# A change to a kernel

A Trainium2 kernel in raw Bass. Each change is traced through the code before it is run; then its result is given, and at the end why.

## The inputs

From the reference program:

~~~python
kernel_name = 'mk_seq_postln_d1_jaxref_r4_7e9052'
~~~

The reference program's inputs, by name, type and shape:

~~~text
L0_attn_x: float32 [8, 1024, 256]
L0_attn_Wq: float32 [256, 256]
L0_attn_bq: float32 [256]
L0_attn_Wk: float32 [256, 256]
L0_attn_bk: float32 [256]
L0_attn_Wv: float32 [256, 256]
L0_attn_bv: float32 [256]
L0_attn_Wo: float32 [256, 256]
L0_attn_bo: float32 [256]
L0_attn_gamma: float32 [256]
L0_attn_beta: float32 [256]
L0_ffn_w_gate: float32 [704, 256]
L0_ffn_w_up: float32 [704, 256]
L0_ffn_w_down: float32 [256, 704]
~~~

## The kernel

This version passes the check below. Parts that the changes do not touch are left out, as marked.

~~~python
from contextlib import ExitStack
import concourse.bass as bass
from concourse import mybir
F32 = mybir.dt.float32
F32R = mybir.dt.float32r
F16 = mybir.dt.float16
BF16 = mybir.dt.bfloat16
U16 = mybir.dt.uint16
U32 = mybir.dt.uint32
I32 = mybir.dt.int32
ALU = mybir.AluOpType
ACT = mybir.ActivationFunctionType
AX = mybir.AxisListType
P = 128
BLK = 16
HD = 16
EPS_K = 1e-6
EPS_LN = 1e-5
# ... lines 19 to 23 left out
def after(eng, sem, count):
    if not (isinstance(count, int) and count <= 0):
        eng.wait_ge(sem, count)
def build(nc, x, Wq, bq, Wk, bk, Wv, bv, Wo, bo, gamma, beta, w_gate, w_up, w_down, out):
    B, S, D = x.shape
    I = w_gate.shape[0]
    KT = D // P
# ... lines 31 to 36 stand in the diff
    VB, VC = VW // BLK, 8
    DB, IB = D // BLK, I // BLK
# ... lines 39 to 43 left out
    with ExitStack() as ctx:
        def sb(name, shape, dt=F32):
            return ctx.enter_context(nc.sbuf_tensor(name, shape, dt))
        def sem(name):
            return ctx.enter_context(nc.semaphore(name))
        resid = sb("resid", [P, T, DB, BLK])
        ident = sb("ident", [P, P])
        actT_hi = sb("actT_hi", [P, 2048], F32R)
        actT_lo = sb("actT_lo", [P, 2048], F32R)
        wkv_hi, wkv_lo = (sb(f"wkv_{n}", [P, KT, 2 * D], F32R) for n in ("hi", "lo"))
        wq_hi, wq_lo = (sb(f"wq_{n}", [P, KT, D], F32R) for n in ("hi", "lo"))
        wo_sb = sb("wo_sb", [P, KT, D])
# ... lines 56 to 68 stand in the diff
            at[0] += words
# ... lines 70 to 78 stand in the diff
        mo = take(KT * D).rearrange("p (m d) -> p m d", m=KT)
        qexp = take(2 * 512).rearrange("p (s n) -> p s n", s=2)
        qrelu = take(2 * 512).rearrange("p (s n) -> p s n", s=2)
        qfT = take(KT * S).rearrange("p (m n) -> p m n", m=KT)
        at_y1 = at[0]
# ... lines 84 to 99 stand in the diff
        vq = take(VW).rearrange("p (s n) -> p s n", s=2)
        va = take(2 * VC * P).rearrange("p (s n) -> p s n", s=2)
        gact = take(2 * IH).rearrange("p (s n) -> p s n", s=2)
# ... lines 103 to 109 left out
        NW = 2 * I * D // P + D * I // P
# ... lines 111 to 113 left out
        wkv_st = scratch[:, o:o + KT * 2 * D].rearrange("p (k n) -> p k n", k=KT)
        wq_st = scratch[:, o + 1024:o + 1024 + KT * D].rearrange("p (k n) -> p k n", k=KT)
        wsmall = 4 * [None]
# ... lines 117 to 122 stand in the diff
            return a.rearrange("p (g e) -> p g e", e=BLK)
        def each(a):
            return a.unsqueeze(2).broadcast_to([P, a.shape[1], BLK])
        xT_hi, xT_lo = (a[:, :].rearrange("p (k n) -> p k n", k=KT) for a in (actT_hi, actT_lo))
        vT_hi, vT_lo = (a[:, :].rearrange("p (s c n) -> p s c n", s=2, c=VC) for a in (actT_hi, actT_lo))
        def f32(a):
            return a.bitcast(F32)
        ps = [ctx.enter_context(nc.psum_tensor(f"bank{i}", [P, 512], F32)) for i in range(8)]
        consts_in, watt_in, wffn_in = sem("consts_in"), sem("watt_in"), sem("wffn_in")
        consts_set, small_set = sem("consts_set"), sem("small_set")
        watt_hi, watt_lo = sem("watt_hi"), sem("watt_lo")
        w_amax, w_nudged, w_scale_s, w_scaled, w_f16, w_half, w_rounded, w_deq, mask_s = (
            sem(n) for n in ("w_amax", "w_nudged", "w_scales", "w_scaled", "w_f16", "w_half", "w_rounded", "w_deq", "mask"))
# ... lines 136 to 154 stand in the diff
        vT_ps, vT_hi_s, vT_lo_s = sem("vT_ps"), sem("vT_hi"), sem("vT_lo")
        gu_ps, g_act, h_s = sem("gu_ps"), sem("g_act"), sem("h_done")
        dn_ps, r3_s, st3_s, mv3_s, ve3_s, rstd3_s, nmean3_s, nmr3_s, ob_s = (
            sem(n) for n in ("dn_ps", "r3_done", "st3_done", "mv3_done", "ve3_done", "rstd3_done", "nmean3_done",
# ... lines 159 to 161 left out
        DW = KT * I
        CH = [(0, DW), (DW, DW + 6 * D), (DW + 6 * D, NW)]
        WG = []
# ... lines 165 to 172 left out
        W_BANKS = (2, 3, 6, 7)
# ... lines 174 to 177 left out
        def there(t):
            return not isinstance(t, int) or 0 <= t < T
        def joint(n):
            return there(n) or there(n - 3)
# ... lines 182 to 191 left out
        def _(sp):
# ... lines 193 to 215 left out
            with sp.Fori(0, B) as b:
                t0 = b * TPB
                for r in range(NP):
                    sp.wait_ge(ob_s, t0 + (2 * r + 2))
                    sp.dma_start(out_rows[bass.ds(b * P, P), r * 2 * D:(r + 1) * 2 * D],
                                 ob[:, r % 2, :, :].rearrange("p j d -> p (j d)")).then_inc(stored[r % 2], 16)
            for i in range(2):
# ... lines 223 to 232 stand in the diff
            def x_transpose(t0, r):
                for j in (2 * r, 2 * r + 1):
# ... lines 235 to 237 left out
                    for k in range(KT):
                        last = nc.tensor.transpose(ps[j % 2][:, k * P:(k + 1) * P], xin[:, j, k * P:(k + 1) * P],
                                                   ident[:, :])
                    last.then_inc(xT_ps, 1)
# ... lines 242 to 251 stand in the diff
                    after(pe, kvt_s, t0)
# ... lines 253 to 259 stand in the diff
            def q_project(t0, g):
                for m in range(KT):
# ... lines 262 to 276 left out
            def attend(t0, r):
                for j in (2 * r, 2 * r + 1):
                    if j == 0:
                        pe.wait_ge(mo_sb, t0 + TPB)
                    if j % HALF == 0:
# ... lines 282 to 315 stand in the diff
                for i, c in enumerate(cols):
                    last = nc.tensor.transpose(ps[W_BANKS[g % 4]][:, i * P:(i + 1) * P], wa[:, c:c + P], ident[:, :])
                last.then_inc(wT_ps, 1)
            pe.wait_ge(wT_lo, len(WG))
            with pe.Fori(1, B) as b:
                batch(b * TPB)
            batch(T, new=False)
# ... lines 323 to 330 stand in the diff
                    last = split_product(ps[2 * half + w][:, 0:IH], lambda k: (vT_hi[:, s, k, :], vT_lo[:, s, k, :]),
                                         lambda k: (wgu_hi[:, k, c], wgu_lo[:, k, c]), KT)
                last.then_inc(gu_ps, 1)
            def turn(n, s):
# ... lines 335 to 337 left out
                for c in range(c0, c1):
                    last = nc.tensor.transpose(ps[4 + c // 4][:, (c % 4) * P:(c % 4 + 1) * P],
# ... lines 340 to 346 stand in the diff
                split_product(ps[6 + s][:, 0:D],
# ... lines 348 to 361 stand in the diff
                step(t, t % 4)
# ... lines 363 to 385 stand in the diff
                nc.scalar.activation(wqn[:, a:b], halves(wy[:, a:b]), ACT.Copy, scale=F16_ONE).then_inc(w_f16, 1)
            def x_high(t0, r):
                for j in (2 * r, 2 * r + 1):
                    act.wait_ge(xT_ps, t0 + (j + 1))
                    nc.scalar.activation(xT_hi[:, :, j * P:(j + 1) * P],
# ... lines 391 to 462 stand in the diff
                nc.scalar.activation(hi, wg_view(g), ACT.Copy).then_inc(wT_hi, 1)
# ... lines 464 to 487 left out
            def ln3_apply(t, n):
                s = n % 2
                act.wait_ge(nmr3_s, t + 1)
                if s == 0:
                    after(act, stored[n // 2], (t - n) * 4)
                nc.scalar.activation(ob[:, n // 2, s, :], r3[:, s, :], ACT.Identity, scale=rstd3[:, s:s + 1],
                                     bias=nmr3[:, s:s + 1]).then_inc(ob_s, 1)
            def step(t, n):
# ... lines 496 to 499 left out
                if joint(t + 2):
# ... lines 501 to 508 stand in the diff
            for t in range(8):
                step(t, t % 4)
# ... lines 511 to 529 stand in the diff
                dve.wait_ge(sem_sn, v)
                nc.vector.reciprocal(inv_, sn_).then_inc(sem_sc, 1)
            def half_up(q, sem_half, sem_round, v):
                nc.vector.tensor_scalar(q, q, ROUND_HALF, None, ALU.add).then_inc(sem_half, 1)
                dve.wait_ge(sem_half, v)
                nc.vector.tensor_scalar(q, q, ROUND_MASK, None, ALU.bitwise_and).then_inc(sem_round, 1)
            def w_scales(c):
                g = slice(CH[c][0] // BLK, CH[c][1] // BLK)
                dve.wait_ge(wffn_in, 5 * 16)
                nc.vector.tensor_reduce(wam[:, g], blocks(wraw[:, CH[c][0]:CH[c][1]]), AX.X, ALU.max,
                                        apply_absolute_value=True).then_inc(w_amax, 1)
                dve.wait_ge(w_amax, c + 1)
                scales_of(wam[:, g], wsn[:, g], ws14[:, g], winv[:, g], w_nudged, w_scale_s, c + 1)
            def w_round(c):
                dve.wait_ge(w_f16, c + 1)
                half_up(wqn[:, CH[c][0]:CH[c][1]].bitcast(U16), w_half, w_rounded, c + 1)
            def x_low(t0, r):
                for j in (2 * r, 2 * r + 1):
                    c = slice(j * P, (j + 1) * P)
# ... lines 549 to 562 stand in the diff
                nc.vector.scalar_tensor_tensor(out=kf[:, r % 2, :], in0=kexp.rearrange("p j c -> p (j c)"), scalar=1.0,
                                               in1=krelu.rearrange("p j c -> p (j c)"), op0=ALU.min,
# ... lines 565 to 584 stand in the diff
                                               in0=qexp[:, u % 2, :], scalar=1.0, in1=qrelu[:, u % 2, :],
                                               op0=ALU.min, op1=ALU.add).then_inc(q_feat, 2)
            def ln1_stats(t0, r):
                v = t0 + (2 * r + 2)
                for jj in range(2):
                    j = 2 * r + jj
# ... lines 591 to 597 stand in the diff
                    nc.vector.bn_stats(st1[:, jj, :], y1[:, r % 2, jj, :]).then_inc(st1_s, 1)
                dve.wait_ge(st1_s, v)
# ... lines 600 to 611 stand in the diff
                for jj in range(2):
                    nc.vector.bn_stats(st2[:, jj, :], w1[:, r % 2, jj, :]).then_inc(st2_s, 1)
                dve.wait_ge(st2_s, v)
# ... lines 615 to 675 stand in the diff
                dve.wait_ge(wT_hi, g + 1)
                nc.vector.tensor_tensor(lo, wg_view(g), f32(hi), ALU.subtract).then_inc(wT_lo, 1)
# ... lines 678 to 714 left out
            def residual(t, s):
                dve.wait_ge(dn_ps, t + 1)
                after(dve, ob_s, t - 1)
                nc.vector.tensor_tensor(r3[:, s, :].unsqueeze(1), ps[6 + s][:, 0:D].unsqueeze(1),
                                        x1(t).rearrange("p t g e -> p t (g e)"), ALU.add).then_inc(r3_s, 1)
            def ln3_stats(t, s):
                dve.wait_ge(r3_s, t + 1)
                nc.vector.bn_stats(st3[:, s, :], r3[:, s, :]).then_inc(st3_s, 1)
            def ln3_mean(t, s):
                dve.wait_ge(st3_s, t + 1)
                nc.vector.nop(nofuse=True)
                nc.vector.bn_aggr(mv3[:, s, :], st3[:, s, :]).then_inc(mv3_s, 1)
            def ln3_var(t, s):
                dve.wait_ge(mv3_s, t + 1)
# ... lines 729 to 749 stand in the diff
                    gated(t, s, 1)
# ... lines 751 to 763 left out
                step(t, t % 4)
# ... lines 765 to 771 stand in the diff
            nc.gpsimd.memset(ident[:, :], 0.0).then_inc(consts_set, 1)
# ... lines 773 to 779 left out
            nc.gpsimd.affine_select(out=hm, in_=hm, compare_op=ALU.is_ge, fill=0.0, base=0,
                                    pattern=[[-HD, P // HD], [0, HD]], channel_multiplier=1).then_inc(mask_s, 1)
# ... lines 782 to 790 stand in the diff
                nc.gpsimd.tensor_tensor(blocks(wy[:, a:b]), blocks(wraw[:, a:b]), each(winv[:, a // BLK:b // BLK]),
                                        ALU.mult).then_inc(w_scaled, 1)
            def w_deq_chunk(c):
                a, b = CH[c]
                pool.wait_ge(w_rounded, c + 1)
                nc.gpsimd.tensor_tensor(blocks(wa[:, a:b]), blocks(wqn[:, a:b]), each(ws14[:, a // BLK:b // BLK]),
                                        ALU.mult).then_inc(w_deq, 1)
# ... lines 798 to 834 stand in the diff
            batch(T, new=False)
            nc.gpsimd.drain().then_inc(phase_a, 1)
            pool.wait_ge(phase_a, 4)
            def over_scales(n, s):
                pool.wait_ge(scale_s, n + 1)
                after(pool, f16_s, n - 1)
                if there(n - 3):
                    last = nc.gpsimd.tensor_tensor(blocks(vy[:, s, D:VW]), blocks(h[:, 1 - s, :]), each(inv[:, s, DB:VB]),
# ... lines 843 to 854 left out
            def ln3_root(t, s):
                pool.wait_ge(ve3_s, t + 1)
                nc.gpsimd.tensor_tensor(rstd3[:, s:s + 1], ve3[:, s:s + 1], mhalf[:, :], ALU.pow).then_inc(rstd3_s, 1)
                nc.gpsimd.tensor_tensor(nmean3[:, s:s + 1], mv3[:, s, 0:1], mone[:, :], ALU.mult).then_inc(nmean3_s, 1)
                pool.wait_ge(rstd3_s, t + 1)
                pool.wait_ge(nmean3_s, t + 1)
                nc.gpsimd.tensor_tensor(nmr3[:, s:s + 1], nmean3[:, s:s + 1], rstd3[:, s:s + 1],
                                        ALU.mult).then_inc(nmr3_s, 1)
# ... lines 863 to 870 stand in the diff
                over_scales(n, n)
# ... lines 872 to 874 left out
                step(t, t % 4)
# ... lines 876 to 882 stand in the diff
def kernel(**inputs):
# ... lines 884 to 898 left out
~~~

## The check

Each version is built for the chip and then run in the instruction-level simulator with its race detector on. The run must end, and the outputs must be finite and agree with the reference within bounds. A version can fail by a data race, a semaphore race, a deadlock, NaN or inf, wrong values, a read of memory that it has not written, or a refusal by the build. The simulator fills memory that was never written with NaN and refuses most reads of bytes that still belong to an earlier tile.

## Change 1, to the kernel above

~~~diff
--- before.py
+++ after.py
@@ -31,6 +31,7 @@
     TPB = S // P
     T = B * TPB
     HALF = TPB // 2
+    STEPS = 6
     NP = TPB // 2
     IH = I // 2
     VW = D + I
@@ -56,13 +57,11 @@
         wgu_hi, wgu_lo = (sb(f"wgu_{n}", [P, KT, 2 * I], F32R) for n in ("hi", "lo"))
         wd_hi, wd_lo = (sb(f"wd_{n}", [P, HC, D], F32R) for n in ("hi", "lo"))
         headmask = sb("headmask", [P, P])
-        bkv_b = sb("bkv_b", [P, 2 * D])
+        rows = sb("rows", [2, 3 * D + P], F32R)
         bq_c = sb("bq_c", [P, KT])
-        bo_b, gamma_b, cb_b = (sb(n, [P, D]) for n in ("bo_b", "gamma_b", "cb_b"))
+        gamma_b, beta_b = (sb(n, [P, D]) for n in ("gamma_b", "beta_b"))
         mhalf = sb("mhalf", [P, 1])
         mone = sb("mone", [P, 1])
-        eps_k = sb("eps_k", [P, 1])
-        eps_ln = sb("eps_ln", [P, 1])
         arena = sb("arena", [P, 18200])
         at = [0]
         def take(words):
@@ -70,9 +69,10 @@
             assert at[0] <= 18200, at[0]
             return arena[:, at[0] - words:at[0]]
         xin = take(TPB * D).rearrange("p (j d) -> p j d", d=D)
-        kvb = take(3 * 2 * 2 * D).rearrange("p (r j c) -> p r j c", r=3, j=2)
+        vb = take(3 * 2 * D).rearrange("p (r j c) -> p r j c", r=3, j=2)
         kexp = take(2 * D).rearrange("p (j c) -> p j c", j=2)
         krelu = take(2 * D).rearrange("p (j c) -> p j c", j=2)
+        ksq = take(2 * D)
         kf = take(2 * 2 * D).rearrange("p (s n) -> p s n", s=2)
         khat = take(2 * 2 * D).rearrange("p (s j c) -> p s j c", s=2, j=2)
         kvt = take(KT * P).rearrange("p (m d) -> p m d", m=KT)
@@ -84,16 +84,12 @@
         y1 = take(2 * 2 * D).rearrange("p (s j d) -> p s j d", s=2, j=2)
         z1 = take(2 * D).rearrange("p (j d) -> p j d", j=2)
         w1 = take(2 * 2 * D).rearrange("p (s j d) -> p s j d", s=2, j=2)
-        xbo = take(TPB * D).rearrange("p (j d) -> p j d", d=D)
-        ssq = take(32)
-        klog = take(32)
-        kseed = take(32)
-        ku, kv_ = take(32), take(32)
-        knorm = take(64).rearrange("p (s n) -> p s n", s=2)
+        xbeta = take(TPB * D).rearrange("p (j d) -> p j d", d=D)
+        ssq, kse = take(32), take(32)
+        knorm = take(32)
         st1, st2 = (take(12).rearrange("p (j n) -> p j n", j=2) for _ in range(2))
         mv1, mv2 = (take(4).rearrange("p (j n) -> p j n", j=2) for _ in range(2))
-        log1, seed1, u1, v1, rstd1, nmr1 = (take(2) for _ in range(6))
-        log2, seed2, u2, v2, rstd2 = (take(2) for _ in range(5))
+        ve1, rstd1, nmr1, ve2, rstd2, nmr2 = (take(2) for _ in range(6))
         at[0] = 0
         am, sn, s14, inv = (take(2 * VB).rearrange("p (s n) -> p s n", s=2) for _ in range(4))
         vy = take(2 * VW).rearrange("p (s n) -> p s n", s=2)
@@ -117,6 +113,8 @@
         for i in range(4):
             wsmall[i] = arena[:, at_y1 + i * 264:at_y1 + (i + 1) * 264]
         wam, wsn, ws14, winv = wsmall
+        rows_st = w1.rearrange("p s j d -> p (s j d)")[0:2, 0:3 * D + P]
+        rows_hi = actT_lo[0:2, 0:3 * D + P]
         def halves(y):
             return y.bitcast(BF16).rearrange("p (n two) -> p n two", two=2)[:, :, 1]
         def blocks(a):
@@ -136,19 +134,17 @@
         wT_ps, wT_hi, wT_lo = sem("wT_ps"), sem("wT_hi"), sem("wT_lo")
         x_in = [sem(f"x_in{i}") for i in range(2)]
         xT_ps, xT_hi_s, xT_lo_s = sem("xT_ps"), sem("xT_hi_done"), sem("xT_lo_done")
-        kv_ps, kv_biased, k_act, k_feat, k_sq, k_ssq, k_seed, k_u, k_v, k_norm, k_hat, kv_acc = (
-            sem(n) for n in ("kv_ps", "kv_biased", "k_act", "k_feat", "k_sq", "k_ssq", "k_seed", "k_u", "k_v",
-                             "k_norm", "k_hat", "kv_acc"))
+        rows_in, rows_st_s, rows_hi_s, rows_lo_s, rows_s = sem("rows_in"), sem("rows_whole"), sem("rows_hi"), sem("rows_lo"), sem("rows_done")
+        kv_ps, v_s, k_act, k_feat, k_sq, k_ssq, k_se, k_norm, k_hat, kv_acc = (
+            sem(n) for n in ("kv_ps", "v_copied", "k_act", "k_feat", "k_sq", "k_ssq", "k_eps", "k_norm", "k_hat", "kv_acc"))
         kvt_s, mo_ps, mo_sb = sem("kvt_done"), sem("mo_ps"), sem("mo_sb")
         q_ps, q_act, q_feat = sem("q_ps"), sem("q_act"), sem("q_feat")
         x_plus = sem("x_plus")
-        o_ps, y1_s, st1_s, mv1_s, log1_s, seed1_s, u1_s, v1_s, rstd1_s, nmr1_s, z1_s, zg_s, zx_s, w1_s = (
-            sem(n) for n in ("o_ps", "y1_done", "st1_done", "mv1_done", "log1_done", "seed1_done", "u1_done", "v1_done",
-                             "rstd1_done", "nmr1_done", "z1_done", "zg_done", "zx_done", "w1_done"))
-        st2_s, mv2_s, log2_s, seed2_s, u2_s, v2_s, rstd2_s, x1_s = (
-            sem(n) for n in ("st2_done", "mv2_done", "log2_done", "seed2_done", "u2_done", "v2_done", "rstd2_done",
-                             "x1_done"))
-        klog_s = sem("klog_done")
+        o_ps, y1_s, st1_s, mv1_s, ve1_s, rstd1_s, nmr1_s, z1_s, zg_s, w1_s = (
+            sem(n) for n in ("o_ps", "y1_done", "st1_done", "mv1_done", "ve1_done", "rstd1_done", "nmr1_done", "z1_done",
+                             "zg_done", "w1_done"))
+        st2_s, mv2_s, ve2_s, rstd2_s, nmr2_s, x1_s = (
+            sem(n) for n in ("st2_done", "mv2_done", "ve2_done", "rstd2_done", "nmr2_done", "x1_done"))
         phase_a = sem("phase_a")
         am_s, sn_s, scale_s, scaled, f16_s, half_s, round_s, deq_s, pad_s = (
             sem(n) for n in ("amax", "nudged", "scales", "scaled", "f16", "half", "rounded", "dequantised", "pad"))
@@ -223,10 +219,10 @@
                 sp.wait_ge(stored[i], 16 * T // 4)
         @block.tensor
         def _(pe):
-            def split_product(dst, stat, mov, n):
+            def split_product(dst, stat, mov, n, begun=False):
                 for k in range(n):
                     (sh, sl), (mh, ml) = stat(k), mov(k)
-                    nc.tensor.matmul(dst, sl, mh, start=(k == 0), stop=False)
+                    nc.tensor.matmul(dst, sl, mh, start=(k == 0 and not begun), stop=False)
                     nc.tensor.matmul(dst, sh, ml, start=False, stop=False)
                     last = nc.tensor.matmul(dst, sh, mh, start=False, stop=(k == n - 1))
                 return last
@@ -242,10 +238,12 @@
             def kv_project(t0, r):
                 for j in (2 * r, 2 * r + 1):
                     pe.wait_ge(xT_lo_s, t0 + (j + 1))
-                    after(pe, kv_biased, t0 + (j - 1))
+                    after(pe, k_act, t0 + 2 * r)
+                    after(pe, v_s, t0 + 2 * r)
                     c = slice(j * P, (j + 1) * P)
+                    nc.tensor.matmul(ps[2 + j % 2][:, :], rows[:, 3 * D:], rows[:, 0:2 * D], start=True, stop=False)
                     split_product(ps[2 + j % 2][:, :], lambda k: (xT_hi[:, k, c], xT_lo[:, k, c]),
-                                  lambda k: (wkv_hi[:, k, :], wkv_lo[:, k, :]), KT).then_inc(kv_ps, 1)
+                                  lambda k: (wkv_hi[:, k, :], wkv_lo[:, k, :]), KT, begun=True).then_inc(kv_ps, 1)
             def kv_accumulate(t0, r):
                 pe.wait_ge(k_hat, t0 + (2 * r + 2))
                 if r == 0:
@@ -253,7 +251,7 @@
                 for jj in range(2):
                     j = 2 * r + jj
                     for m in range(KT):
-                        last = nc.tensor.matmul(ps[4 + m][:, 0:P], kvb[:, r % 3, jj, D + m * P:D + (m + 1) * P],
+                        last = nc.tensor.matmul(ps[4 + m][:, 0:P], vb[:, r % 3, jj, m * P:(m + 1) * P],
                                                 khat[:, r % 2, jj, m * P:(m + 1) * P],
                                                 start=(j == 0), stop=(j == TPB - 1))
                     last.then_inc(kv_acc, 1)
@@ -282,34 +280,35 @@
                         pe.wait_ge(q_feat, t0 + (HALF * (j // HALF + 1)))
                     if j >= 2:
                         pe.wait_ge(y1_s, t0 + (j - 1))
+                    nc.tensor.matmul(ps[6 + j % 2][:, 0:D], rows[:, 3 * D:], rows[:, 2 * D:3 * D], start=True, stop=False)
                     for m in range(KT):
                         last = nc.tensor.matmul(ps[6 + j % 2][:, 0:D], qfT[:, m, j * P:(j + 1) * P], mo[:, m, :],
-                                                start=(m == 0), stop=(m == KT - 1))
+                                                start=False, stop=(m == KT - 1))
                     last.then_inc(o_ps, 1)
             def batch(t0, new=True, old=True):
                 if new:
                     x_transpose(t0, 0)
                     x_transpose(t0, 1)
-                for r in range(NP):
-                    if old:
-                        attend(t0 - TPB, r)
-                    if new:
-                        kv_project(t0, r)
-                        if r < 2:
-                            x_transpose(t0, r + 2)
-                        else:
-                            kv_accumulate(t0, r - 2)
+                for s in range(STEPS):
+                    if new and s < NP:
+                        kv_project(t0, s)
+                    if new and s < 2:
+                        x_transpose(t0, s + 2)
+                    if old and s < NP:
+                        attend(t0 - TPB, s)
+                    if new and s >= NP:
+                        q_project(t0, s - NP)
+                    if new and s >= 2:
+                        kv_accumulate(t0, s - 2)
                 if new:
-                    q_project(t0, 0)
-                    kv_accumulate(t0, 2)
-                    q_project(t0, 1)
-                    kv_accumulate(t0, 3)
                     kv_out(t0)
             pe.wait_ge(consts_set, 2)
-            pe.wait_ge(watt_lo, 3)
+            pe.wait_ge(watt_lo, 2)
+            pe.wait_ge(rows_s, 2)
             batch(0, old=False)
             pe.wait_ge(w_deq, len(CH))
-            pe.wait_ge(kv_biased, TPB)
+            pe.wait_ge(k_act, TPB)
+            pe.wait_ge(v_s, TPB)
             pe.wait_ge(mo_sb, TPB)
             for g, (cols, _, _) in enumerate(WG):
                 after(pe, wT_lo, g - 3)
@@ -323,8 +322,6 @@
             nc.tensor.drain().then_inc(phase_a, 1)
             pe.wait_ge(phase_a, 4)
             def gate_up(t, s, half):
-                if half == 0:
-                    pe.wait_ge(vT_lo_s, t + 1)
                 after(pe, h_s, 2 * t + (half - 1))
                 for w in range(2):
                     c = slice(w * I + half * IH, w * I + (half + 1) * IH)
@@ -340,7 +337,6 @@
                                                va[:, s, c * P:(c + 1) * P], ident[:, :])
                 last.then_inc(vT_ps, 1)
             def down(t, s):
-                pe.wait_ge(vT_lo_s, t + 4)
                 after(pe, r3_s, t - 1)
                 rows = [min(P, I - k * P) for k in range(HC)]
                 js = (s + 1) % 2
@@ -348,14 +344,16 @@
                               lambda k: (vT_hi[0:rows[k], js, XC + k, :], vT_lo[0:rows[k], js, XC + k, :]),
                               lambda k: (wd_hi[0:rows[k], k, :], wd_lo[0:rows[k], k, :]), HC).then_inc(dn_ps, 1)
             def step(t, n):
+                if joint(t):
+                    pe.wait_ge(vT_lo_s, t + 1)
                 if there(t):
                     gate_up(t, n % 2, 0)
                 if joint(t + 1):
                     turn(t + 1, (n + 1) % 2)
                 if there(t):
                     gate_up(t, n % 2, 1)
-                if there(t - 2):
-                    down(t - 2, n % 2)
+                if there(t - 3):
+                    down(t - 3, (n + 1) % 2)
             pe.wait_ge(pad_s, 1)
             turn(0, 0)
             for t in range(8):
@@ -363,23 +361,23 @@
             with pe.Fori(2, T // 4 - 1) as i:
                 for n in range(4):
                     step(i * 4 + n, n)
-            for t in range(T - 4, T + 3):
+            for t in range(T - 4, T + 4):
                 step(t, t % 4)
         @block.scalar
         def _(act):
-            act.dma_start(bkv_b[:, 0:D], bk.partition_broadcast(P)).then_inc(consts_in, 16)
-            act.dma_start(bkv_b[:, D:2 * D], bv.partition_broadcast(P)).then_inc(consts_in, 16)
+            for i, row in enumerate((bk, bv, bo)):
+                act.dma_start(rows_st[:, i * D:(i + 1) * D], row.partition_broadcast(2)).then_inc(rows_in, 16)
+            act.dma_start(beta_b[:, :], beta.partition_broadcast(P)).then_inc(consts_in, 16)
             act.dma_start(bq_c[:, :], bq.rearrange("(m p) -> p m", p=P), allow_slow_non_contiguous=True).then_inc(consts_in, 16)
             act.dma_start(wo_sb[:, :, :], Wo.rearrange("(k p) n -> p k n", p=P)).then_inc(consts_in, 16)
-            act.dma_start(bo_b[:, :], bo.partition_broadcast(P)).then_inc(consts_in, 16)
             act.dma_start(gamma_b[:, :], gamma.partition_broadcast(P)).then_inc(consts_in, 16)
-            act.dma_start(cb_b[:, :], beta.partition_broadcast(P)).then_inc(consts_in, 16)
-            nc.scalar.preload_act_table_set("natural_log_exp_and_others")
+            nc.scalar.preload_act_table_set("exp_and_others")
             act.wait_ge(watt_in, 48)
             nc.scalar.activation(wkv_hi[:, :, :], wkv_st, ACT.Copy).then_inc(watt_hi, 1)
             nc.scalar.activation(wq_hi[:, :, :], wq_st, ACT.Copy).then_inc(watt_hi, 1)
-            act.wait_ge(consts_in, 7 * 16)
-            act.wait_ge(small_set, 4)
+            act.wait_ge(rows_st_s, 1)
+            nc.scalar.activation(rows_hi, rows_st, ACT.Copy).then_inc(rows_hi_s, 1)
+            act.wait_ge(consts_in, 4 * 16)
             def w_f16_chunk(c):
                 a, b = CH[c]
                 act.wait_ge(w_scaled, c + 1)
@@ -391,72 +389,55 @@
                                          ps[j % 2][:, 0:D].rearrange("p (k n) -> p k n", k=KT),
                                          ACT.Copy).then_inc(xT_hi_s, 1)
             def k_maps(t0, r):
-                act.wait_ge(kv_biased, t0 + (2 * r + 2))
-                nc.scalar.activation(kexp, kvb[:, r % 3, :, 0:D], ACT.Exp)
-                nc.scalar.activation(krelu, kvb[:, r % 3, :, 0:D], ACT.Relu).then_inc(k_act, 2)
+                for jj in range(2):
+                    act.wait_ge(kv_ps, t0 + (2 * r + jj + 1))
+                    nc.scalar.activation(kexp[:, jj, :], ps[2 + jj][:, 0:D], ACT.Exp)
+                    nc.scalar.activation(krelu[:, jj, :], ps[2 + jj][:, 0:D], ACT.Relu).then_inc(k_act, 1)
             def k_squares(t0, r):
                 act.wait_ge(k_feat, t0 + (2 * r + 2))
-                nc.scalar.activation(kexp.rearrange("p j c -> p (j c)"), kf[:, r % 2, :], ACT.Square).then_inc(k_sq, 2)
-            def k_seeds(t0, r):
-                act.wait_ge(k_ssq, t0 + (2 * r + 2))
-                nc.scalar.activation(klog, ssq, ACT.Ln, bias=eps_k[:, :]).then_inc(klog_s, 2)
-                act.wait_ge(klog_s, t0 + (2 * r + 2))
-                nc.scalar.activation(kseed, klog, ACT.Exp, scale=-0.5).then_inc(k_seed, 2)
+                nc.scalar.activation(ksq, kf[:, r % 2, :], ACT.Square).then_inc(k_sq, 2)
             def q_maps(t0, u):
                 act.wait_ge(q_ps, t0 + (2 * (u + 1)))
                 after(act, q_feat, t0 + (2 * (u - 1)))
                 b = bq_c[:, u % KT:u % KT + 1]
                 nc.scalar.activation(qexp[:, u % 2, :], ps[6 + u % 2][:, :], ACT.Exp, bias=b)
                 nc.scalar.activation(qrelu[:, u % 2, :], ps[6 + u % 2][:, :], ACT.Relu, bias=b).then_inc(q_act, 2)
-            def ln_seed(t0, r, mv, eps, log, seed, s_mv, s_log, s_seed):
-                act.wait_ge(s_mv, t0 + (2 * r + 2))
-                nc.scalar.activation(log, mv[:, :, 1], ACT.Ln, bias=eps[:, :]).then_inc(s_log, 2)
-                act.wait_ge(s_log, t0 + (2 * r + 2))
-                nc.scalar.activation(seed, log, ACT.Exp, scale=-0.5).then_inc(s_seed, 2)
-            def ln1_seed(t0, r):
-                ln_seed(t0, r, mv1, eps_k, log1, seed1, mv1_s, log1_s, seed1_s)
-            def ln2_seed(t0, r):
-                ln_seed(t0, r, mv2, eps_ln, log2, seed2, mv2_s, log2_s, seed2_s)
             def ln1_apply(t0, r):
                 act.wait_ge(nmr1_s, t0 + (2 * r + 2))
                 for jj in range(2):
                     last = nc.scalar.activation(z1[:, jj, :], y1[:, r % 2, jj, :], ACT.Identity,
                                                 scale=rstd1[:, jj:jj + 1], bias=nmr1[:, jj:jj + 1])
                 last.then_inc(z1_s, 2)
+            def ln2_apply(t0, r):
+                act.wait_ge(nmr2_s, t0 + (2 * r + 2))
+                for jj in range(2):
+                    nc.scalar.activation(resid[:, bass.ds(t0 + (2 * r + jj), 1), :, :].rearrange("p t g e -> p (t g e)"),
+                                         w1[:, r % 2, jj, :], ACT.Identity, scale=rstd2[:, jj:jj + 1],
+                                         bias=nmr2[:, jj:jj + 1]).then_inc(x1_s, 1)
             def batch(t0, new=True, old=True, weights=False):
                 u0 = t0 - TPB
                 if new:
                     x_high(t0, 0)
                     x_high(t0, 1)
-                for r in range(NP):
-                    if old:
-                        ln1_seed(u0, r)
-                    if new:
-                        k_maps(t0, r)
-                        if r < 2:
-                            x_high(t0, r + 2)
-                    if old and r > 0:
-                        ln2_seed(u0, r - 1)
-                    if old:
-                        ln1_apply(u0, r)
-                    if new and r == 3:
-                        q_maps(t0, 0)
-                    if new:
-                        k_squares(t0, r)
-                    if new and r == 3:
-                        q_maps(t0, 1)
-                    if new:
-                        k_seeds(t0, r)
-                    if weights and r > 0:
-                        w_f16_chunk(r - 1)
+                for s in range(STEPS):
+                    if old and 0 <= s - 1 < NP:
+                        ln1_apply(u0, s - 1)
+                    if new and s < 2:
+                        x_high(t0, s + 2)
+                    if new and s < NP:
+                        k_maps(t0, s)
+                        k_squares(t0, s)
+                    if new and s >= NP:
+                        q_maps(t0, 2 * (s - NP))
+                        q_maps(t0, 2 * (s - NP) + 1)
+                    if old and s >= 2:
+                        ln2_apply(u0, s - 2)
+                    if weights and 0 <= s - 1 < len(CH):
+                        w_f16_chunk(s - 1)
                 if new:
-                    q_maps(t0, 2)
-                    q_maps(t0, 3)
                     for m in range(KT):
                         act.wait_ge(mo_ps, t0 + (4 * (m + 1)))
                         nc.scalar.activation(mo[:, m, :], ps[6 + m][:, 0:D], ACT.Copy).then_inc(mo_sb, 4)
-                if old:
-                    ln2_seed(u0, NP - 1)
             batch(0, old=False, weights=True)
             for g, (_, hi, _) in enumerate(WG):
                 act.wait_ge(wT_ps, g + 1)
@@ -501,8 +482,8 @@
                     to_f16(t + 2, n % 2)
                 if there(t):
                     silu(t, 1)
-                if there(t - 3):
-                    ln3_apply(t - 3, (n + 1) % 4)
+                if there(t - 4):
+                    ln3_apply(t - 4, n)
             to_f16(0, 0)
             to_f16(1, 1)
             high(0, 0)
@@ -511,19 +492,27 @@
             with act.Fori(2, T // 4 - 1) as i:
                 for n in range(4):
                     step(i * 4 + n, n)
-            for t in range(T - 4, T + 3):
+            for t in range(T - 4, T + 4):
                 step(t, t % 4)
         @block.vector
         def _(dve):
             nc.vector.memset(mhalf[:, :], -0.5).then_inc(small_set, 1)
             nc.vector.memset(mone[:, :], -1.0).then_inc(small_set, 1)
-            nc.vector.memset(eps_k[:, :], EPS_K).then_inc(small_set, 1)
-            nc.vector.memset(eps_ln[:, :], EPS_LN).then_inc(small_set, 1)
+            nc.vector.memset(rows_st[:, 3 * D:], 1.0).then_inc(small_set, 1)
             for i, (lo, hi, st) in enumerate(((wkv_lo, wkv_hi, wkv_st), (wq_lo, wq_hi, wq_st))):
                 dve.wait_ge(watt_hi, i + 1)
                 nc.vector.tensor_tensor(lo[:, :, :], st, f32(hi[:, :, :]), ALU.subtract).then_inc(watt_lo, 1)
-            dve.wait_ge(consts_in, 7 * 16)
-            nc.vector.tensor_tensor(cb_b[:, :], cb_b[:, :], bo_b[:, :], ALU.subtract).then_inc(watt_lo, 1)
+            dve.wait_ge(rows_in, 3 * 16)
+            dve.wait_ge(consts_in, 4 * 16)
+            dve.wait_ge(small_set, 3)
+            nc.vector.tensor_tensor(rows_st[:, 2 * D:3 * D], rows_st[:, 2 * D:3 * D], beta_b[0:2, :],
+                                    ALU.subtract).then_inc(rows_st_s, 1)
+            dve.wait_ge(rows_hi_s, 1)
+            nc.vector.tensor_tensor(rows[:, 0:3 * D], rows_st[:, 0:3 * D], f32(rows_hi[:, 0:3 * D]),
+                                    ALU.subtract).then_inc(rows_lo_s, 1)
+            nc.vector.tensor_copy(rows[:, 3 * D:], f32(rows_hi[:, 3 * D:])).then_inc(rows_s, 1)
+            dve.wait_ge(rows_lo_s, 1)
+            nc.vector.tensor_copy(rows[0:1, 0:3 * D], f32(rows_hi[0:1, 0:3 * D])).then_inc(rows_s, 1)
             def scales_of(a, sn_, s14_, inv_, sem_sn, sem_sc, v):
                 nc.vector.tensor_scalar(sn_, a, NUDGE / 6.0, SCALE_MIN * NUDGE, ALU.mult, ALU.max).then_inc(sem_sn, 1)
                 nc.vector.tensor_scalar(s14_, a, 1.0 / 6.0 / F16_ONE, SCALE_MIN / F16_ONE, ALU.mult, ALU.max)
@@ -549,14 +538,12 @@
                     dve.wait_ge(xT_hi_s, t0 + (j + 1))
                     nc.vector.tensor_tensor(xT_lo[:, :, c], ps[j % 2][:, 0:D].rearrange("p (k n) -> p k n", k=KT),
                                             f32(xT_hi[:, :, c]), ALU.subtract).then_inc(xT_lo_s, 1)
-            def kv_bias(t0, r):
+            def v_copy(t0, r):
                 if r == 3:
                     dve.wait_ge(kv_acc, t0 + 2)
                 for jj in range(2):
-                    j = 2 * r + jj
-                    dve.wait_ge(kv_ps, t0 + (j + 1))
-                    nc.vector.tensor_tensor(kvb[:, r % 3, jj, :], ps[2 + j % 2][:, :], bkv_b[:, :],
-                                            ALU.add).then_inc(kv_biased, 1)
+                    dve.wait_ge(kv_ps, t0 + (2 * r + jj + 1))
+                    nc.vector.tensor_copy(vb[:, r % 3, jj, :], ps[2 + jj][:, D:2 * D]).then_inc(v_s, 1)
             def k_features(t0, r):
                 dve.wait_ge(k_act, t0 + (2 * r + 2))
                 after(dve, k_hat, t0 + (2 * r - 2))
@@ -565,20 +552,10 @@
                                                op1=ALU.add).then_inc(k_feat, 2)
             def k_sums(t0, r):
                 dve.wait_ge(k_sq, t0 + (2 * r + 2))
-                nc.vector.tensor_reduce(ssq, kexp.rearrange("p j (g e) -> p (j g) e", e=HD), AX.X,
-                                        ALU.add).then_inc(k_ssq, 2)
-            def root(v, eps, seed, var, a, b, dst, s_seed, s_a, s_b, s_dst):
-                dve.wait_ge(s_seed, v)
-                nc.vector.scalar_tensor_tensor(out=a, in0=var, scalar=eps, in1=seed, op0=ALU.add,
-                                               op1=ALU.mult).then_inc(s_a, 2)
-                dve.wait_ge(s_a, v)
-                nc.vector.scalar_tensor_tensor(out=b, in0=a, scalar=-0.5, in1=seed, op0=ALU.mult,
-                                               op1=ALU.mult).then_inc(s_b, 2)
-                dve.wait_ge(s_b, v)
-                nc.vector.scalar_tensor_tensor(out=dst, in0=b, scalar=1.5, in1=seed, op0=ALU.add,
-                                               op1=ALU.mult).then_inc(s_dst, 2)
-            def k_norms(t0, r):
-                root(t0 + (2 * r + 2), EPS_K, kseed, ssq, ku, kv_, knorm[:, r % 2, :], k_seed, k_u, k_v, k_norm)
+                nc.vector.tensor_reduce(ssq, ksq.rearrange("p (g e) -> p g e", e=HD), AX.X, ALU.add).then_inc(k_ssq, 2)
+                dve.wait_ge(k_ssq, t0 + (2 * r + 2))
+                after(dve, k_norm, t0 + 2 * r)
+                nc.vector.tensor_scalar(kse, ssq, EPS_K, None, ALU.add).then_inc(k_se, 2)
             def q_features(t0, u):
                 dve.wait_ge(q_act, t0 + (2 * (u + 1)))
                 nc.vector.scalar_tensor_tensor(out=qfT[:, u % KT, (u // KT) * 512:(u // KT + 1) * 512],
@@ -591,7 +568,7 @@
                     dve.wait_ge(o_ps, t0 + (j + 1))
                     if jj == 0:
                         dve.wait_ge(x_plus, v)
-                    nc.vector.tensor_tensor(y1[:, r % 2, jj, :], ps[6 + j % 2][:, 0:D], xbo[:, j, :],
+                    nc.vector.tensor_tensor(y1[:, r % 2, jj, :], ps[6 + j % 2][:, 0:D], xbeta[:, j, :],
                                             ALU.add).then_inc(y1_s, 1)
                 dve.wait_ge(y1_s, v)
                 for jj in range(2):
@@ -600,12 +577,13 @@
                 nc.vector.nop(nofuse=True)
                 for jj in range(2):
                     nc.vector.bn_aggr(mv1[:, jj, :], st1[:, jj, :]).then_inc(mv1_s, 1)
-            def ln1_norm(t0, r):
-                v = t0 + (2 * r + 2)
-                root(v, EPS_K, seed1, mv1[:, :, 1], u1, v1, rstd1, seed1_s, u1_s, v1_s, rstd1_s)
-                dve.wait_ge(rstd1_s, v)
-                nc.vector.scalar_tensor_tensor(out=nmr1, in0=mv1[:, :, 0], scalar=-1.0, in1=rstd1, op0=ALU.mult,
-                                               op1=ALU.mult).then_inc(nmr1_s, 2)
+            def add_eps(t0, r, mv, eps, ve, s_mv, s_ve):
+                dve.wait_ge(s_mv, t0 + (2 * r + 2))
+                nc.vector.tensor_scalar(ve, mv[:, :, 1], eps, None, ALU.add).then_inc(s_ve, 2)
+            def shift(t0, r, mv, rstd, nmr, s_rstd, s_nmr):
+                dve.wait_ge(s_rstd, t0 + (2 * r + 2))
+                nc.vector.scalar_tensor_tensor(out=nmr, in0=mv[:, :, 0], scalar=-1.0, in1=rstd, op0=ALU.mult,
+                                               op1=ALU.mult).then_inc(s_nmr, 2)
             def ln2_stats(t0, r):
                 v = t0 + (2 * r + 2)
                 dve.wait_ge(w1_s, v)
@@ -615,61 +593,44 @@
                 nc.vector.nop(nofuse=True)
                 for jj in range(2):
                     nc.vector.bn_aggr(mv2[:, jj, :], st2[:, jj, :]).then_inc(mv2_s, 1)
-            def ln2_apply(t0, r):
-                v = t0 + (2 * r + 2)
-                root(v, EPS_LN, seed2, mv2[:, :, 1], u2, v2, rstd2, seed2_s, u2_s, v2_s, rstd2_s)
-                dve.wait_ge(rstd2_s, v)
-                for jj in range(2):
-                    nc.vector.tensor_scalar(resid[:, bass.ds(t0 + (2 * r + jj), 1), :, :].rearrange("p t g e -> p (t g e)"),
-                                            w1[:, r % 2, jj, :], mv2[:, jj, 0:1], rstd2[:, jj:jj + 1],
-                                            ALU.subtract, ALU.mult).then_inc(x1_s, 1)
             def batch(t0, new=True, old=True, weights=False):
                 u0 = t0 - TPB
                 if new:
                     x_low(t0, 0)
                     x_low(t0, 1)
-                if old:
-                    ln1_stats(u0, 0)
+                for s in range(STEPS):
+                    if old and 0 <= s - 1 < NP:
+                        shift(u0, s - 1, mv1, rstd1, nmr1, rstd1_s, nmr1_s)
+                    if new and 0 <= s - 1 < NP:
+                        k_sums(t0, s - 1)
+                    if new and s < 2:
+                        x_low(t0, s + 2)
+                    if old and s >= 2:
+                        ln2_stats(u0, s - 2)
+                    if new and s < NP:
+                        v_copy(t0, s)
+                    if old and s >= 2:
+                        add_eps(u0, s - 2, mv2, EPS_LN, ve2, mv2_s, ve2_s)
+                    if new and s < NP:
+                        k_features(t0, s)
+                    if old and s < NP:
+                        ln1_stats(u0, s)
+                    if old and s >= 2:
+                        shift(u0, s - 2, mv2, rstd2, nmr2, rstd2_s, nmr2_s)
+                    if old and s < NP:
+                        add_eps(u0, s, mv1, EPS_K, ve1, mv1_s, ve1_s)
+                    if new and s >= NP:
+                        q_features(t0, 2 * (s - NP))
+                        q_features(t0, 2 * (s - NP) + 1)
+                    if weights and s < len(CH):
+                        w_scales(s)
+                    if weights and 0 <= s - 2 < len(CH):
+                        w_round(s - 2)
                 if new:
-                    kv_bias(t0, 0)
-                for r in range(NP):
-                    if new:
-                        if r < 2:
-                            x_low(t0, r + 2)
-                        k_features(t0, r)
-                        if r < 3:
-                            kv_bias(t0, r + 1)
-                    if old:
-                        ln1_norm(u0, r)
-                        if r > 0:
-                            ln2_stats(u0, r - 1)
-                    if new:
-                        if r == 3:
-                            q_features(t0, 0)
-                        k_sums(t0, r)
-                        if r == 3:
-                            q_features(t0, 1)
-                        k_norms(t0, r)
-                    if old:
-                        if r > 0:
-                            ln2_apply(u0, r - 1)
-                        if r < 3:
-                            ln1_stats(u0, r + 1)
-                    if weights:
-                        if r < 3:
-                            w_scales(r)
-                        if r > 0:
-                            w_round(r - 1)
-                if new:
-                    q_features(t0, 2)
-                    q_features(t0, 3)
                     dve.wait_ge(kv_acc, t0 + TPB)
                     for m in range(KT):
                         nc.vector.tensor_tensor(kvt[:, m, :], ps[4 + m][:, 0:P], headmask[:, :],
                                                 ALU.mult).then_inc(kvt_s, 4)
-                if old:
-                    ln2_stats(u0, NP - 1)
-                    ln2_apply(u0, NP - 1)
             dve.wait_ge(consts_set, 4)
             batch(0, old=False, weights=True)
             for g, (_, hi, lo) in enumerate(WG):
@@ -729,21 +690,21 @@
                 nc.vector.tensor_scalar(ve3[:, s:s + 1], mv3[:, s, 1:2], EPS_LN, None, ALU.add).then_inc(ve3_s, 1)
             def step(t, n):
                 s, o = n % 2, (n + 1) % 2
-                done = there(t - 3)
+                done = there(t - 4)
                 if done:
-                    residual(t - 3, o)
+                    residual(t - 4, s)
                 if there(t):
                     gated(t, s, 0)
                 if done:
-                    ln3_stats(t - 3, o)
+                    ln3_stats(t - 4, s)
                 if joint(t + 1):
                     low(t + 1, o)
                 if done:
-                    ln3_mean(t - 3, o)
+                    ln3_mean(t - 4, s)
                 if joint(t + 2):
                     round_off(t + 2, s)
                 if done:
-                    ln3_var(t - 3, o)
+                    ln3_var(t - 4, s)
                 if there(t + 3):
                     amax_x(t + 3, o)
                 if there(t):
@@ -765,7 +726,7 @@
             with dve.Fori(2, T // 4 - 1) as i:
                 for n in range(4):
                     step(i * 4 + n, n)
-            for t in range(T - 4, T + 3):
+            for t in range(T - 4, T + 4):
                 step(t, t % 4)
         @block.gpsimd
         def _(pool):
@@ -782,9 +743,8 @@
             pool.wait_ge(mask_s, 2)
             nc.gpsimd.affine_select(out=hm, in_=hm, compare_op=ALU.is_ge, fill=0.0, base=HD - 1,
                                     pattern=[[HD, P // HD], [0, HD]], channel_multiplier=-1).then_inc(consts_set, 2)
-            pool.wait_ge(small_set, 4)
-            pool.wait_ge(consts_in, 7 * 16)
-            pool.wait_ge(watt_lo, 3)
+            pool.wait_ge(small_set, 3)
+            pool.wait_ge(consts_in, 4 * 16)
             def w_scaled_chunk(c):
                 a, b = CH[c]
                 pool.wait_ge(w_scale_s, c + 1)
@@ -798,37 +758,44 @@
             def x_bias(t0, r):
                 if r % 2 == 0:
                     pool.wait_ge(x_in[r // 2], t0 * 2 + 16)
-                nc.gpsimd.tensor_tensor(xbo[:, 2 * r:2 * r + 2, :], xin[:, 2 * r:2 * r + 2, :],
-                                        bo_b[:, :].unsqueeze(1).broadcast_to([P, 2, D]),
+                nc.gpsimd.tensor_tensor(xbeta[:, 2 * r:2 * r + 2, :], xin[:, 2 * r:2 * r + 2, :],
+                                        beta_b[:, :].unsqueeze(1).broadcast_to([P, 2, D]),
                                         ALU.add).then_inc(x_plus, 2)
             def k_normalise(t0, r):
+                pool.wait_ge(k_se, t0 + (2 * r + 2))
+                nc.gpsimd.tensor_tensor(knorm, kse, mhalf[:, :].broadcast_to([P, 32]), ALU.pow).then_inc(k_norm, 2)
                 pool.wait_ge(k_norm, t0 + (2 * r + 2))
                 after(pool, kv_acc, t0 + (2 * r - 2))
                 nc.gpsimd.tensor_tensor(khat[:, r % 2, :, :].rearrange("p j (g e) -> p (j g) e", e=HD),
-                                        blocks(kf[:, r % 2, :]), each(knorm[:, r % 2, :]),
+                                        blocks(kf[:, r % 2, :]), each(knorm),
                                         ALU.mult).then_inc(k_hat, 2)
             def ln1_affine(t0, r):
                 v = t0 + (2 * r + 2)
                 pool.wait_ge(z1_s, v)
                 nc.gpsimd.tensor_tensor(z1, z1, gamma_b[:, :].unsqueeze(1).broadcast_to([P, 2, D]),
                                         ALU.mult).then_inc(zg_s, 2)
-                nc.gpsimd.tensor_tensor(w1[:, r % 2, :, :], xbo[:, 2 * r:2 * r + 2, :],
-                                        cb_b[:, :].unsqueeze(1).broadcast_to([P, 2, D]), ALU.add).then_inc(zx_s, 2)
                 pool.wait_ge(zg_s, v)
-                pool.wait_ge(zx_s, v)
-                nc.gpsimd.tensor_tensor(w1[:, r % 2, :, :], w1[:, r % 2, :, :], z1, ALU.add).then_inc(w1_s, 2)
+                nc.gpsimd.tensor_tensor(w1[:, r % 2, :, :], z1, xbeta[:, 2 * r:2 * r + 2, :], ALU.add).then_inc(w1_s, 2)
+            def root(t0, r, ve, rstd, s_ve, s_rstd):
+                pool.wait_ge(s_ve, t0 + (2 * r + 2))
+                nc.gpsimd.tensor_tensor(rstd, ve, mhalf[:, :].broadcast_to([P, 2]), ALU.pow).then_inc(s_rstd, 2)
             def batch(t0, new=True, old=True, weights=False):
-                for r in range(NP):
-                    if old:
-                        ln1_affine(t0 - TPB, r)
-                    if new:
-                        x_bias(t0, r)
-                        k_normalise(t0, r)
-                    if weights:
-                        if r < 3:
-                            w_scaled_chunk(r)
-                        if r > 0:
-                            w_deq_chunk(r - 1)
+                u0 = t0 - TPB
+                for s in range(STEPS):
+                    if new and 0 <= s - 1 < NP:
+                        k_normalise(t0, s - 1)
+                    if old and 0 <= s - 1 < NP:
+                        ln1_affine(u0, s - 1)
+                    if old and s >= 2:
+                        root(u0, s - 2, ve2, rstd2, ve2_s, rstd2_s)
+                    if new and 0 <= s - 1 < NP:
+                        x_bias(t0, s - 1)
+                    if old and s < NP:
+                        root(u0, s, ve1, rstd1, ve1_s, rstd1_s)
+                    if weights and 0 <= s - 1 < len(CH):
+                        w_scaled_chunk(s - 1)
+                    if weights and 0 <= s - 2 < len(CH):
+                        w_deq_chunk(s - 2)
             batch(0, old=False, weights=True)
             with pool.Fori(1, B) as b:
                 batch(b * TPB)
@@ -863,8 +830,8 @@
             def step(t, n):
                 if joint(t + 2):
                     over_scales(t + 2, n % 2)
-                if there(t - 3):
-                    ln3_root(t - 3, (n + 1) % 2)
+                if there(t - 4):
+                    ln3_root(t - 4, n % 2)
                 if joint(t + 2):
                     dequantise(t + 2, n % 2)
             for n in range(2):
@@ -876,7 +843,7 @@
             with pool.Fori(2, T // 4 - 1) as i:
                 for n in range(4):
                     step(i * 4 + n, n)
-            for t in range(T - 4, T + 3):
+            for t in range(T - 4, T + 4):
                 step(t, t % 4)
 _INS = ["L0_attn_x", "L0_attn_Wq", "L0_attn_bq", "L0_attn_Wk", "L0_attn_bk", "L0_attn_Wv", "L0_attn_bv", "L0_attn_Wo",
         "L0_attn_bo", "L0_attn_gamma", "L0_attn_beta", "L0_ffn_w_gate", "L0_ffn_w_up", "L0_ffn_w_down"]
~~~

### Trace

1. Hunks, in the diff's order.
 - `STEPS = 6`.
 - Constants: `rows` [2, 3D+P] F32R replaces `bkv_b`/`bo_b`; `beta_b` replaces `cb_b`; the eps tiles go.
 - Arena: `vb`, `ksq`, `xbeta`, `kse`, single `knorm`, and `ve1, rstd1, nmr1, ve2, rstd2, nmr2`, each `take(2)`.
 - `rows_st` lies on `w1`, `rows_hi` on `actT_lo`.
 - Semaphores: `rows_*`, `v_s`, `k_se`, `ve*`, `nmr2_s` come; the log/seed ones go.
 - PE: bias matmuls open banks 2/3 and 6/7; six-step batch; `down` one step later.
 - ACT: reads K from PSUM, new `ln2_apply`, new table set, output at t-4.
 - DVE: rows set-up, `v_copy`, `add_eps`, `shift`, reordered batch.
 - Pool: pow roots, reordered batch, range T+4.

2. Sizes. `NP` is 4 from the fixed `r == 3` and `j % HALF` use, so TPB = 8; `actT_hi` of 2048 words gives KT = 2 and D = 256. The arena shrinks: `kvb` 3072 words becomes `vb` 1536, `ksq` adds 512, and the rest falls. `rows_st` needs 896 of `w1`'s 1024 words. `wsmall` reaches 1056 words past `at_y1`, that is 32 words into `z1`, short of `w1`. Space closes.

3. Rows set-up. Are both rows of `rows` written before PE reads them? DVE waits `rows_in` 48, `consts_in` 64 and `small_set` 3, forms bo - beta, and raises `rows_st_s`. ACT copies to `rows_hi`. DVE writes lo into both partitions, the ones columns, waits `rows_lo_s` 1, then overwrites partition 0 with hi. `pe.wait_ge(rows_s, 2)` follows both last writes, and the lo write precedes the second through `rows_lo_s`. K = 2 then gives hi + lo. Algebra: o + bo - beta + x + beta is y1, and z·gamma + x + beta is w1. Correct.
 `rows_hi` shares bytes with `xT_lo`; `x_low` needs `xT_hi_s`, hence a PE transpose, hence `rows_s` 2. Closed.

4. Pool drops its `watt_lo` wait. `w_scaled_chunk` waits `w_scale_s`, which DVE raises after its first `x_low` calls, and these follow PE's `watt_lo` 2. The staging reads are therefore over.

5. Banks 2/3 now have two readers. ACT: `act.wait_ge(kv_ps, ...)`, then Exp and Relu from `ps[2 + jj][:, 0:D]`. DVE: `dve.wait_ge(kv_ps, t0 + (2 * r + jj + 1))`, then a copy of `ps[2 + jj][:, D:2 * D]`. For r = 0, jj = 0 both are freed by kv_ps = 1 and neither waits for the other. The Trainium skill's PSUM page says that a ScalarE read and a VectorE read of one bank and quadrant at once raise `PSUM_COLLISION`, disjoint columns included. This is a hazard on the chip; whether the simulator treats two reads so is not shown. PE's rewriting is guarded by `k_act` and `v_s` at t0+2r.

6. K path buffers. `kexp`: `k_maps(s+1)` follows `k_squares(s)`, which waits `k_feat(s)`. `ksq`: `k_squares(s+1)` waits `k_feat(s+1)`, which DVE issues after `k_sums(s)`. `kse`: `after(dve, k_norm, t0 + 2 * r)`. `knorm` is rewritten by Pool after Pool's own read of the same partitions, and each Q7 core runs its share in program order. `vb` slot 0 for r = 3 waits `kv_acc` t0+2. Closed.

7. Deadlock. At step s, DVE's `shift` for LN1 needs `rstd1` of s-1, which Pool makes at step s-1 from `ve1` of DVE step s-1. `k_sums(s-1)` needs ACT step s-1. `ln2_stats(s-2)` needs Pool step s-1. The LN2 `shift(s-2)` needs Pool's LN2 root in step s, behind `k_normalise(s-1)` and `ln1_affine(s-1)`, both fed by early parts of step s. `attend(s)` needs y1 of an earlier pair. No cycle appears.

8. LN1 scalars. Can Pool overwrite `rstd1` for r+1 while ACT still uses r? Pool step r+1 runs `ln1_affine(r)` first, with `pool.wait_ge(z1_s, v)`, so ACT has finished. `nmr1` for r+1 waits `rstd1_s` and inherits that. Closed.

9. LN2 scalars. `rstd2` and `nmr2` have two words and no r-dependent slot. Who holds Pool's root of r+1 back until ACT's `ln2_apply(r)` has read `rstd2`? Root r+1 is at Pool step r+3, `ln2_apply(r)` at ACT step r+2.
 - r = 0: Pool step 3 first runs `ln1_affine(u0, 2)`, waiting for z1 of r = 2, issued at ACT step 3 after `ln2_apply(0)` of step 2. Ordered.
 - r = 1: Pool step 4 runs `ln1_affine(u0, 3)`, after ACT step 4's `ln1_apply(3)`, after `ln2_apply(1)` of step 3. Ordered.
 - r = 2: Pool step 5 has `0 <= s - 1 < NP` false (4 < 4), so neither `ln1_affine` nor `k_normalise` runs. `root(u0, 3, ve2, rstd2, ...)` waits only `ve2_s` at u0+8.

10. Following `ve2_s` for r = 3. DVE step 5 issues `ln2_stats(3)` on `w1_s` u0+8, then `add_eps(3)`. `w1_s` comes from Pool step 4, fed by z1 of r = 3, which ACT issues at the start of step 4, before `ln2_apply(2)` at that step's end. DVE step 4 ends with `q_features(t0, 0)` and `(t0, 1)`, waiting on `q_maps`; ACT issues those in step 4 also before `ln2_apply(u0, 2)`. The later `q_features(2)` and `(3)` come after the LN2 `shift(3)`. `ln2_apply` raises only `x1_s`, which neither `root`, `add_eps` nor `shift` waits on.

11. So Pool's write of `rstd2` for r = 3 and ACT's read of it as `scale=rstd2[:, jj:jj + 1]` for r = 2 are unordered. DVE's `shift(3)` writes `nmr2` after only `rstd2_s`, and `bias=nmr2[:, jj:jj + 1]` of `ln2_apply(2)` is equally unprotected. This happens in every batch with `old`, including `batch(T, new=False)`, where not even the q waits exist.

12. Remaining places. `w1` slot reuse: Pool's write for r waits z1(r), issued after `ln2_apply(r-2)`. `xbeta`: `x_bias(s-1)` follows `ln1_affine(s-1)` on Pool. FFN: `down(t-3)` under `vT_lo_s` t+1 is the old wait u+4; its slot parity holds, and the output tile t-4 keeps n mod 4 and its `stored` count. T+4 covers the last tile.

13. Weighing. The values and the step order hold, so neither deadlock nor a wrong formula is expected. The missing edge on `rstd2`/`nmr2` is in fully printed lines and is present on every schedule as a lack of ordering, though the late read need not happen in time. The concurrent reads of banks 2/3 are met earlier and fall in the same class if they count. A race report is forecast.

Verdict before the run: it fails with a data race (chance of passing: 10 in 100).

### Result

The version failed with a data race.

~~~text
PsumBankConflict: PSUM bank conflict (core 0): DVE READ(bank2) and the earlier Activation READ(bank2) both use PSUM bank 2, partitions 0-31, and nothing orders them: the earlier instruction is Activation instruction #18 and engine DVE is only synchronized with Activation instructions through #16.
Prior Instruction I-1586 : ACT Activation out=[dt.float32@arena_set+4096:[[18200, 128], [1, 256]]] in=[dt.float32@bank2_set:[[512, 128], [1, 256]], 0, 1, 0] func=ActivationFunctionType.Relu  update:S[k_act]++1
Current Instruction I-2248 : DVE TensorCopy wait:S[kv_ps]>=1 out=[dt.float32@arena_set+2048:[[18200, 128], [1, 256]]] in=[dt.float32@bank2_set+256:[[512, 128], [1, 256]]]  update:S[v_copied]++1
~~~

## Trying a fix

Trace step 5 found it: ACT #18, the Relu on bank2, and DVE's TensorCopy share only `kv_ps` 1; DVE knows ACT through #16. The copy must wait for `k_act`. Steps 9 to 11's unordered `rstd2`/`nmr2` needs `x1_s` before Pool's LN2 root.

~~~diff
--- before.py
+++ after.py
@@ -544,4 +544,5 @@
                 for jj in range(2):
                     dve.wait_ge(kv_ps, t0 + (2 * r + jj + 1))
+                    dve.wait_ge(k_act, t0 + (2 * r + jj + 1))
                     nc.vector.tensor_copy(vb[:, r % 3, jj, :], ps[2 + jj][:, D:2 * D]).then_inc(v_s, 1)
             def k_features(t0, r):
@@ -788,4 +789,5 @@
                         ln1_affine(u0, s - 1)
                     if old and s >= 2:
+                        after(pool, x1_s, u0 + 2 * (s - 2))
                         root(u0, s - 2, ve2, rstd2, ve2_s, rstd2_s)
                     if new and 0 <= s - 1 < NP:
~~~

Relu raises `k_act` once per bank, after Exp, so both ACT reads precede the DVE copy. ACT reaches those reads without that copy. `x1_s` at u0 + 2r counts every earlier `ln2_apply`; `shift` inherits that order through `rstd2_s`, and the awaited work lies one step back, so no cycle appears. The remaining risks are bank waits of `q_project` on left-out lines, the new Pool buffers' reuse, and numerical bounds of the `pow` roots, none yet exercised. Chance of passing: 77 in 100.

The patched version failed with a data race.

~~~text
RaceCondition: Single-core race (core 0)
WRITE(arena) without proper synchronization with prior op READ(arena) which is Pool instruction #12, but this WRITE is only synchronized with Pool instructions through #11.
Prior Instruction I-3411 :  PL TensorTensor out=[dt.float32@arena_set+6144:[[18200, 128], [1, 512]]] in=[dt.float32@arena_set+5120:[[18200, 128], [1, 512]], dt.float32@arena_set+16704:[[18200, 128], [1, 32], [0, 16]]] op=AluOpType.mult  update:S[k_hat]+=2
Current Instruction I-3417 :  PL TensorTensor out=[dt.float32@arena_set+16704:[[18200, 128], [1, 32]]] in=[dt.float32@arena_set+16672:[[18200, 128], [1, 32]], dt.float32@mhalf_set:[[1, 128], [0, 32]]] op=AluOpType.pow  update:S[k_norm]+=2
~~~

### A second try, on top of the first

The first fault is gone; another that it hid now shows. Pool #12, the `k_hat` multiply, reads the 32 words at arena+16704, `knorm`. The next pair's pow overwrites them while Pool is known complete only through #11, whose `k_norm` the multiply awaited. The change set this off by merging `knorm`'s two slots and moving its writer to Pool; trace step 6 wrongly relied on program order. The pow needs `k_hat` at t0 + 2r, which counts every earlier multiply. The same slip stands at `x_bias`: the changed `ln1_affine` reads `xbeta` in its last add, and Pool then overwrites that pair without awaiting `w1_s`. Count t0 + 2r + 2 - TPB covers that add. Waits at the two writers keep the single buffers of the change.

~~~diff
--- before.py
+++ after.py
@@ -760,4 +760,5 @@
                 if r % 2 == 0:
                     pool.wait_ge(x_in[r // 2], t0 * 2 + 16)
+                after(pool, w1_s, t0 + (2 * r + 2 - TPB))
                 nc.gpsimd.tensor_tensor(xbeta[:, 2 * r:2 * r + 2, :], xin[:, 2 * r:2 * r + 2, :],
                                         beta_b[:, :].unsqueeze(1).broadcast_to([P, 2, D]),
@@ -765,4 +766,5 @@
             def k_normalise(t0, r):
                 pool.wait_ge(k_se, t0 + (2 * r + 2))
+                after(pool, k_hat, t0 + 2 * r)
                 nc.gpsimd.tensor_tensor(knorm, kse, mhalf[:, :].broadcast_to([P, 32]), ALU.pow).then_inc(k_norm, 2)
                 pool.wait_ge(k_norm, t0 + (2 * r + 2))
~~~

Both waits name increments of instructions already issued by Pool, so they cannot close a cycle. `k_hat` rises by 2 per pair, and `w1_s` too; in batch 0 the `w1_s` count is at most zero and is skipped. Other reused Pool and DVE buffers, such as `rstd1`, `ssq`, `mv1` and `mv2`, inherit order from later waits. Left-out waits, the rounding of the bias rows and the numerical bounds remain the risk. Chance of passing: 80 in 100.

The patched version passed the check.

The patched version passes, so with all four waits no race is reported; it was not run on a chip. The bank order is a cure; `x1_s` and `w1_s` were not tested alone. The last patch adds order that a chip does not need: "wrongly relied on program order" holds for the race detector only, as each Q7 core finishes its own share first. `kv_ps` beside `k_act` is redundant.

## Why change 1 failed

The deciding rule is in the first message and in the Trainium skill's PSUM page: two engines may not use one bank and quadrant together, reads against reads and disjoint columns included.

In the kernel before the change, DVE's `kv_bias` alone read banks 2/3 for the K/V product; ACT read the SBUF tile `kvb` after `kv_biased`. By that page a chip is harmed too, whenever the reads overlap: error 1004, and mostly wrong data for the colliding readers.

The second run adds a rule of the race detector: a Pool write over bytes that an earlier Pool instruction reads needs a wait or an explicit drain that shows that instruction complete. Before the change DVE wrote `knorm`, in two slots by `r % 2`, and waited for `k_hat` of the pair two before in `k_features`.

The trace in hindsight. Step 5 found the reported pair and its bank rule, but left open whether the simulator counts two reads; the first message settles that it does. Step 13 put more weight on the `rstd2`/`nmr2` gap, but rightly said that the bank reads are met earlier: they come in the first batch, where `old=False` runs no LN2.

Steps 9 to 11 stand by the code, but no run reported that gap: the first try added the `x1_s` wait before the LN2 root was run with the bank fault gone.

Step 6 called `knorm` closed by program order on each Q7 core. That holds for a chip, since both instructions start at partition 0, but the race detector does not accept it, as the second run shows.

Step 12's "`x_bias(s-1)` follows `ln1_affine(s-1)` on Pool" is the same argument for `xbeta`. The patched version waits `w1_s` there; whether its lack would be reported was not run.

To carry over. When a change makes a second engine read a PSUM bank in the same 32-partition quadrant, check that a wait, direct or through a chain of waits, puts one reader after the other; a shared wait on the producing matmul orders neither, even for disjoint columns. When it moves a buffer's writer onto the engine that reads it, check that a wait or an explicit drain covers the earlier read, because the race detector does not take Pool's program order for it.
